# Issue and completion tracking of the final output stores

A Trainium2 kernel in raw Bass, reviewed for correctness before it was run.

## The reference

~~~python
import numpy as np
import jax
import jax.numpy as jnp
def _softmax(x, axis=-1):
    return jax.nn.softmax(x, axis=axis)
def _gelu(x):
    return jax.nn.gelu(x, approximate=True)
def _silu(x):
    return jax.nn.silu(x)
def _sigmoid(x):
    return jax.nn.sigmoid(x)
def _layernorm(x, axis=-1, eps=1e-05):
    m = jnp.mean(x, axis=axis, keepdims=True)
    v = jnp.var(x, axis=axis, keepdims=True)
    return (x - m) / jnp.sqrt(v + eps)
def _scatter_add(tgt, idx, src, axis=0):
    return tgt.at[idx].add(src)
def _segment_sum(src, seg, n):
    return jax.ops.segment_sum(src, seg, n)
kernel_name = 'mk_metaformer_d1_conv_nchw128_r2_5d9802'
def setup_inputs(seed: int=0):
    np.random.seed(seed)
    _w = jnp.asarray
    def _rec_inputs():
        import jax
        import jax.numpy as jnp
        _gk = jax.random.key(seed)
        x = -0.0005207 + 1.001 * jax.random.normal(jax.random.fold_in(_gk, 1), (4, 64, 32, 32), jnp.float32)
        return x
    x = _rec_inputs()
    def _L0_conv_setup():
        import jax, jax.numpy as jnp
        import numpy as np
        KS, STRIDE, PAD, GROUPS = (7, 1, 3, 8)
        def _patches(a, fH, fW):
            cols = []
            for ki in range(KS):
                rows = []
                for kj in range(KS):
                    rows.append(a[:, :, ki:ki + (fH - 1) * STRIDE + 1:STRIDE, kj:kj + (fW - 1) * STRIDE + 1:STRIDE])
                cols.append(jnp.stack(rows, axis=-1))
            return jnp.stack(cols, axis=-2)
        key = jax.random.key(seed)
        ks = jax.random.split(key, 6)
        B, C, H, W = (4, 64, 32, 32)
        O = 64
        rel_size = O // GROUPS // 2
        return {'x': jax.random.normal(ks[0], (B, C, H, W), jnp.float32), 'wq': jax.random.normal(ks[1], (O, C), jnp.float32) * 0.05, 'wk': jax.random.normal(ks[2], (O, C), jnp.float32) * 0.05, 'wv': jax.random.normal(ks[3], (O, C), jnp.float32) * 0.05, 'rel_x': jax.random.normal(ks[4], (rel_size, KS), jnp.float32), 'rel_y': jax.random.normal(ks[5], (O // GROUPS - rel_size, KS), jnp.float32)}
    _L0_conv_all = _L0_conv_setup()
    _L0_conv_in = {k: v for k, v in _L0_conv_all.items() if k in ('wq', 'wk', 'wv', 'rel_x', 'rel_y')}
    del _L0_conv_all
    def _L0_ffn_setup():
        import jax, jax.numpy as jnp
        import numpy as np
        NB, NOPS = (33, 19)
        D, H = (64, 256)
        B, S = (8, 512)
        CARRY_OPS = [0, 1, 2, 10, 11, 12, 13]
        def _build_masks():
            am = np.zeros((NB, NOPS), dtype=bool)
            fm = np.zeros((NB, NOPS), dtype=bool)
            fm[0, :] = True
            for b in range(1, 8):
                am[b, CARRY_OPS] = True
                fm[b, CARRY_OPS] = True
            am[8, [14, 15, 8, 9]] = True
            fm[8, [14, 15, 8, 9]] = True
            for b in range(16, 32):
                fm[b, [3, 4]] = True
            am[32, [10, 11, 12, 13]] = True
            fm[32, [5, 6, 7, 2, 4, 10, 11, 12, 13]] = True
            return (jnp.asarray(am), jnp.asarray(fm))
        key = jax.random.key(seed)
        ks = jax.random.split(key, 9)
        sd = 1.0 / np.sqrt(D)
        sh = 1.0 / np.sqrt(H)
        am, fm = _build_masks()
        return {'x': jax.random.normal(ks[0], (B, S, D), jnp.float32), 'ffn_w1': jax.random.normal(ks[1], (NB, NOPS, D, H), jnp.float32) * sd, 'ffn_b1': jnp.zeros((NB, NOPS, H), jnp.float32), 'ffn_w2': jax.random.normal(ks[2], (NB, NOPS, H, D), jnp.float32) * sh, 'ffn_b2': jnp.zeros((NB, NOPS, D), jnp.float32), 'wq': jax.random.normal(ks[3], (NB, NOPS, D, D), jnp.float32) * sd, 'wk': jax.random.normal(ks[4], (NB, NOPS, D, D), jnp.float32) * sd, 'wv': jax.random.normal(ks[5], (NB, NOPS, D, D), jnp.float32) * sd, 'wo': jax.random.normal(ks[6], (NB, NOPS, D, D), jnp.float32) * sd, 'attn_mask': am, 'ffn_mask': fm}
    _L0_ffn_all = _L0_ffn_setup()
    _L0_ffn_in = {k: v for k, v in _L0_ffn_all.items() if k in ('ffn_w1', 'ffn_b1', 'ffn_w2', 'ffn_b2', 'wq', 'wk', 'wv', 'wo', 'attn_mask', 'ffn_mask')}
    del _L0_ffn_all
    return {'x': x, 'L0_conv_wq': _L0_conv_in['wq'], 'L0_conv_wk': _L0_conv_in['wk'], 'L0_conv_wv': _L0_conv_in['wv'], 'L0_conv_rel_x': _L0_conv_in['rel_x'], 'L0_conv_rel_y': _L0_conv_in['rel_y'], 'L0_ffn_ffn_w1': _L0_ffn_in['ffn_w1'], 'L0_ffn_ffn_b1': _L0_ffn_in['ffn_b1'], 'L0_ffn_ffn_w2': _L0_ffn_in['ffn_w2'], 'L0_ffn_ffn_b2': _L0_ffn_in['ffn_b2'], 'L0_ffn_wq': _L0_ffn_in['wq'], 'L0_ffn_wk': _L0_ffn_in['wk'], 'L0_ffn_wv': _L0_ffn_in['wv'], 'L0_ffn_wo': _L0_ffn_in['wo'], 'L0_ffn_attn_mask': _L0_ffn_in['attn_mask'], 'L0_ffn_ffn_mask': _L0_ffn_in['ffn_mask']}
def reference(x, L0_conv_wq, L0_conv_wk, L0_conv_wv, L0_conv_rel_x, L0_conv_rel_y, L0_ffn_ffn_w1, L0_ffn_ffn_b1, L0_ffn_ffn_w2, L0_ffn_ffn_b2, L0_ffn_wq, L0_ffn_wk, L0_ffn_wv, L0_ffn_wo, L0_ffn_attn_mask, L0_ffn_ffn_mask):
    import jax
    import jax.numpy as jnp
    def _L0_conv_ref(x, wq, wk, wv, rel_x, rel_y):
        import jax, jax.numpy as jnp
        import numpy as np
        KS, STRIDE, PAD, GROUPS = (7, 1, 3, 8)
        def _patches(a, fH, fW):
            cols = []
            for ki in range(KS):
                rows = []
                for kj in range(KS):
                    rows.append(a[:, :, ki:ki + (fH - 1) * STRIDE + 1:STRIDE, kj:kj + (fW - 1) * STRIDE + 1:STRIDE])
                cols.append(jnp.stack(rows, axis=-1))
            return jnp.stack(cols, axis=-2)
        B, C, H, W = x.shape
        O = wq.shape[0]
        rel_size = rel_x.shape[0]
        xp = jnp.pad(x, ((0, 0), (0, 0), (PAD, PAD), (PAD, PAD)))
        pH, pW = (H + 2 * PAD, W + 2 * PAD)
        fH, fW = ((pH - KS) // STRIDE + 1, (pW - KS) // STRIDE + 1)
        q = jnp.einsum('oc,bchw->bohw', wq, xp)
        k = jnp.einsum('oc,bchw->bohw', wk, xp)
        v = jnp.einsum('oc,bchw->bohw', wv, xp)
        h0 = (KS - 1) // 2
        win_q = q[:, :, h0:pH - KS // 2:STRIDE, h0:pW - KS // 2:STRIDE]
        win_q_b = win_q.reshape(B, GROUPS, O // GROUPS, fH, fW)
        qx = win_q_b[:, :, :rel_size]
        qy = win_q_b[:, :, rel_size:]
        bias_x = jnp.einsum('bgxhw,xk->bhwk', qx, rel_x)
        bias_y = jnp.einsum('bgyhw,yk->bhwk', qy, rel_y)
        win_k = _patches(k, fH, fW)
        win_v = _patches(v, fH, fW)
        logits = jnp.einsum('bchw,bchwkl->bhwkl', win_q, win_k)
        logits = logits + bias_x[:, :, :, None, :] + bias_y[:, :, :, :, None]
        attn = jax.nn.softmax(logits.reshape(B, fH, fW, KS * KS), axis=-1)
        attn = attn.reshape(B, fH, fW, KS, KS)
        out = jnp.einsum('bhwkl,bchwkl->bchw', attn, win_v)
        return out
    def _L0_ffn_ref(x, ffn_w1, ffn_b1, ffn_w2, ffn_b2, wq, wk, wv, wo, attn_mask, ffn_mask):
        import jax, jax.numpy as jnp
        import numpy as np
        NB, NOPS = (33, 19)
        D, H = (64, 256)
        B, S = (8, 512)
        CARRY_OPS = [0, 1, 2, 10, 11, 12, 13]
        def _build_masks():
            am = np.zeros((NB, NOPS), dtype=bool)
            fm = np.zeros((NB, NOPS), dtype=bool)
            fm[0, :] = True
            for b in range(1, 8):
                am[b, CARRY_OPS] = True
                fm[b, CARRY_OPS] = True
            am[8, [14, 15, 8, 9]] = True
            fm[8, [14, 15, 8, 9]] = True
            for b in range(16, 32):
                fm[b, [3, 4]] = True
            am[32, [10, 11, 12, 13]] = True
            fm[32, [5, 6, 7, 2, 4, 10, 11, 12, 13]] = True
            return (jnp.asarray(am), jnp.asarray(fm))
        scale = jnp.asarray(1.0 / np.sqrt(D), x.dtype)
        def step(h, p):
            op = jnp.argmax(h[0, 0, :NOPS])
            q = h @ p['wq'][op]
            k = h @ p['wk'][op]
            v = h @ p['wv'][op]
            attn = jax.nn.softmax(jnp.einsum('bqd,bkd->bqk', q, k) * scale, axis=-1)
            y = jnp.einsum('bqk,bkd->bqd', attn, v) @ p['wo'][op]
            h = jnp.where(p['am'][op], y, h)
            z = jax.nn.relu(h @ p['w1'][op] + p['b1'][op]) @ p['w2'][op] + p['b2'][op]
            h = jnp.where(p['fm'][op], z, h)
            return (h, None)
        xs = {'w1': ffn_w1, 'b1': ffn_b1, 'w2': ffn_w2, 'b2': ffn_b2, 'wq': wq, 'wk': wk, 'wv': wv, 'wo': wo, 'am': attn_mask, 'fm': ffn_mask}
        out, _ = jax.lax.scan(step, x, xs)
        return out
    def _gn(v, G=32, eps=1e-05):
        B_, C_, H_, W_ = v.shape
        g = v.reshape(B_, G, C_ // G, H_, W_)
        m = jnp.mean(g, axis=(2, 3, 4), keepdims=True)
        s = jnp.var(g, axis=(2, 3, 4), keepdims=True)
        return ((g - m) / jnp.sqrt(s + eps)).reshape(v.shape)
    def _ln_c(v, eps=1e-06):
        m = jnp.mean(v, axis=1, keepdims=True)
        s = jnp.var(v, axis=1, keepdims=True)
        return (v - m) / jnp.sqrt(s + eps)
    def _ln_t(v, eps=1e-05):
        m = jnp.mean(v, axis=-1, keepdims=True)
        s = jnp.var(v, axis=-1, keepdims=True)
        return (v - m) / jnp.sqrt(s + eps)
    def _to_tokens(v):
        B_, C_, H_, W_ = v.shape
        return v.reshape(B_, C_, H_ * W_).transpose(0, 2, 1)
    def _from_tokens(t, like):
        B_, C_, H_, W_ = like.shape
        return t.transpose(0, 2, 1).reshape(B_, C_, H_, W_)
    x = x + _L0_conv_ref(_ln_c(x), L0_conv_wq, L0_conv_wk, L0_conv_wv, L0_conv_rel_x, L0_conv_rel_y)
    t = _to_tokens(x)
    t = t + _L0_ffn_ref(_ln_t(t), L0_ffn_ffn_w1, L0_ffn_ffn_b1, L0_ffn_ffn_w2, L0_ffn_ffn_b2, L0_ffn_wq, L0_ffn_wk, L0_ffn_wv, L0_ffn_wo, L0_ffn_attn_mask, L0_ffn_ffn_mask)
    x = _from_tokens(t, x)
    return x
_drawn_inputs = setup_inputs
def setup_inputs(seed=0):
    import zlib
    import numpy as np
    out = dict(_drawn_inputs(seed))
    spreads = {'L0_ffn_ffn_b1': (0.0, 0.1), 'L0_ffn_ffn_b2': (0.0, 0.1)}
    factors = {'L0_ffn_wq': 4.493, 'L0_ffn_wk': 5.575}
    for name, (base, spread) in spreads.items():
        noise = np.random.default_rng([zlib.crc32(name.encode()), seed]).standard_normal(out[name].shape)
        drawn = base * np.exp(spread * noise) if base else spread * noise
        out[name] = jnp.asarray(drawn.astype(out[name].dtype))
    for name, factor in factors.items():
        out[name] = (out[name] * factor).astype(out[name].dtype)
    return out
~~~

## The kernel before

This version passed the check below.

Parts that the change does not touch are left out, as marked.

~~~python
from contextlib import ExitStack
import concourse.bass as bass
from concourse import mybir
F32 = mybir.dt.float32
F32R = mybir.dt.float32r
I32 = mybir.dt.int32
U32 = mybir.dt.uint32
U8 = mybir.dt.uint8
ALU = mybir.AluOpType
ACT = mybir.ActivationFunctionType
X = mybir.AxisListType.X
P = 128
C = 64
HH, WW = 32, 32
NPOS = HH * WW
COLS = 2 * NPOS
KS, PAD = 7, 3
HP, WP = HH + 2 * PAD, WW + 2 * PAD
BR, BC = 8, 16
KR, KC = BR + KS - 1, BC + KS - 1
NKEY = KR * KC
NCH, CH = 3, 103
NPAIR = 16
XROW, YROW = 64, 96
TX, TY = 32 + KC - 1, 32 + KR - 1
NB, NOPS, HID = 33, 19, 256
NTILE = 16
NT = 2 * NTILE
NKC = NPOS // P
SCALE = float(C) ** -0.5
LN_C_EPS, LN_T_EPS = 1e-6, 1e-5
VBANK, QKBANK = (4, 5, 6, 0), (1, 2, 3, 7, 4, 5, 6, 0)
ROUNDS = (4, 3, 3)
W2COLS = 2 * C + 2 + 1
def build(nc, x, w_qk, w_q, w_v, bias_tables, key_onehot, masks, ident, mean_mat, spread_mat, iotas,
          attn_mask, ffn_mask, attn_pack, ffn_w1, ffn_pack, out):
    with ExitStack() as ctx:
        def sb(name, shape, dt=F32):
            return ctx.enter_context(nc.sbuf_tensor(name, shape, dt))
        def sem(name):
            return ctx.enter_context(nc.semaphore(name))
        ps = ctx.enter_context(nc.psum_tensor("ps", [P, 8, 512], F32))
        eye = sb("eye", [P, P])
        mean_w = sb("mean_w", [P, P + 2 * 32])
        spread_w = sb("spread_w", [P, 8, P])
        mask_x = sb("mask_x", [P, WW + HH])
        wqk = sb("wqk", [P, 2, P])
        wq_nat = sb("wq_nat", [C, C])
        wv_bd = sb("wv_bd", [P, P])
        rel_tab = sb("rel_tab", [C, TX + TY])
        tabs = sb("tabs", [P, (KC + KR) * 2 * 32])
        gx = tabs[:, 0:KC * 64].rearrange("p (s a r) -> p s a r", a=2, r=32)
        gy = tabs[:, KC * 64:(KC + KR) * 64].rearrange("p (s a r) -> p s a r", a=2, r=32)
        osum = tabs[:, 0:COLS]
        eps_c = sb("eps_c", [P, 2])
        ones_c = sb("ones_c", [P, 1])
        spare = sb("spare", [P, 1])
        x2 = sb("x2", [P, 2, HH, WW])
        xc = sb("xc", [P, COLS])
        sq = sb("sq", [P, COLS])
        h2 = sb("h2", [P, COLS])
        arena = sb("arena", [P, 2 * 2 * NKC * 512])
        n_q, n_k, n_v = 4 * NPOS, 4 * HP * WP, 2 * HP * WP
        q_aug = arena[:, 0:n_q].rearrange("p (a h w) -> p a h w", a=4, w=WW)
        k_aug = arena[:, n_q:n_q + n_k].rearrange("p (a h w) -> p a h w", a=4, w=WP)
        v_pad = arena[:, n_q + n_k:n_q + n_k + n_v].rearrange("p (a h w) -> p a h w", a=2, w=WP)
        prt = arena.rearrange("p (a b c q) -> p a b c q", a=2, b=2, c=NKC)
        q_st = sb("q_st", [P, 2, 2, BR * BC])
        v_st = sb("v_st", [P, 2, NCH * CH])
        v_key = sb("v_key", [P, 2, NCH, P])
        prob = sb("prob", [P, 2, 2, NCH * CH])
        prob_t = sb("prob_t", [P, 2, 2, NCH, P])
        negmax = sb("negmax", [P, 2, 2])
        rowsum = sb("rowsum", [P, 2, 2])
        rinv = sb("rinv", [P, 2, 2])
        masks8 = sb("masks8", [NOPS, 2, NB], U8)
        kinds = sb("kinds", [NOPS, 2, NB])
        iota = sb("iota", [NOPS, NB])
        ahead = sb("ahead", [NOPS, 2, 2 * NB])
        ahead_i = sb("ahead_i", [NOPS, NB + 1], I32)
        table = sb("table", [1, NOPS * (NB + 1)], I32)
        top8 = sb("top8", [1, 8])
        idx8 = sb("idx8", [1, 8], U32)
        wa = sb("wa", [C, 4, C])
        qk_bd = sb("qk_bd", [P, P])
        vo_bd = sb("vo_bd", [P, P])
        h_st = sb("h_st", [P, 2, 2, 2, NPOS], F32R)
        g_st = sb("g_st", [P, 2, 2, NPOS], F32R)
        h_f, g_f = h_st.bitcast(F32), g_st.bitcast(F32)
        vk = sb("vk", [P, 2, NKC, P])
        pr = sb("pr", [P, 2, NPOS])
        w1d = sb("w1d", [P, HID])
        w1_hi = sb("w1_hi", [P, HID], F32R)
        w1_st = sb("w1_st", [P, HID], F32R)
        w2p = sb("w2p", [P, W2COLS])
        hid = xc.rearrange("p (a b) -> p a b", a=4)
        hid2 = sq.rearrange("p (a b) -> p a b", a=4)
        next_steps = nc.dram_tensor("next_steps", (NOPS, NB + 1), I32, kind="Internal").ap()
        names = """x_loaded w_loaded c_loaded m_loaded s_loaded zeroed w_zeroed eps_set
            mean_ready centered squared var_ready std_ready rstd_ready normed
            tab_ready tab_copied qk_ready q_copied k_copied v_ready v_copied bias_ready bias_added
            q_staged v_staged scores_ready negmax_ready exp_done rinv_ready probs_ready
            probs_turned pt_copied v_turned vk_copied pv_done mixed spread_ready
            row_turned dve_step op_max decided passed info_read section_done ffn_done
            table_ready table_spilled table_loaded inv_ready
            aw_loaded fw_loaded fold_ready fold_a fold_d
            g_ready g_high g_low vo_ready vo_copied
            s_ready s_negmax s_exp s_rinv s_prob s_turned s_pt s_pv a_stored
            w1_act w1_dve high_low_act high_low_dve hid_ready relu_act relu_dve hid_down z_ready
            summed stored_0 stored_1""".split()
        S = {n: sem(n) for n in names}
        x_half = [x[2 * h:2 * h + 2].rearrange("b c r w -> c b r w") for h in range(2)]
        o_half = [out[2 * h:2 * h + 2].rearrange("b c r w -> c b (r w)") for h in range(2)]
        x2f = x2.rearrange("p a h w -> p (a h w)")
        block = ctx.enter_context(nc.Block())
        readers = 5
        def routing(eng):
            name = eng.engine.name
            op, entry, step, cur, am, fm, n_att, n_ffn, event = (
                eng.alloc_register(f"{name}_{k}")
                for k in "op entry step cur am fm n_att n_ffn event".split())
            for reg in (n_att, n_ffn, event, cur):
                eng.reg_mov(reg, 0)
            def sections():
                return eng.snap(n_att, min_val=0, max_val=NB) + eng.snap(n_ffn, min_val=0, max_val=NB)
            def load_next():
                eng.wait_ge(S["table_loaded"], 16)
                eng.wait_ge(S["decided"], sections() + 1)
                eng.sem_inc(S["passed"], 1)
                eng.load(op, idx8[0:1, 0:1])
                at = (eng.snap(op, min_val=0, max_val=NOPS - 1) * (NB + 1)
                      + eng.snap(cur, min_val=0, max_val=NB))
                eng.load(entry, table[0:1, bass.ds(at, 1)])
                eng.sem_inc(S["info_read"], 1)
                eng.reg_alu(step, entry, 2, op=ALU.arith_shift_right)
                eng.reg_alu(am, entry, 1, op=ALU.bitwise_and)
                eng.reg_alu(fm, entry, 2, op=ALU.bitwise_and)
                eng.reg_add(cur, step, 1)
            def run_event(attention, feed_forward):
                row = eng.snap(eng.snap(step, min_val=0, max_val=NB - 1) * NOPS
                               + eng.snap(op, min_val=0, max_val=NOPS - 1))
                ev = eng.snap(event, min_val=0, max_val=NB)
                with eng.If(eng.snap(am, min_val=0, max_val=1) > 0):
                    a = eng.snap(n_att, min_val=0, max_val=NB - 1)
                    f = eng.snap(n_ffn, min_val=0, max_val=NB - 1)
                    attention(a, f, ev, row)
                    eng.reg_add(n_att, n_att, 1)
                with eng.If(eng.snap(fm, min_val=0, max_val=2) > 0):
                    a = eng.snap(n_att, min_val=0, max_val=NB)
                    f = eng.snap(n_ffn, min_val=0, max_val=NB - 1)
                    feed_forward(a, f, ev, row)
                    eng.reg_add(n_ffn, n_ffn, 1)
                eng.reg_add(event, event, 1)
                load_next()
            def rounds(counts, attention, feed_forward):
                with eng.Fori(0, counts[0]):
                    with eng.If(eng.snap(step, min_val=0, max_val=NB) < NB):
                        if len(counts) > 1:
                            rounds(counts[1:], attention, feed_forward)
                        else:
                            run_event(attention, feed_forward)
            def run(attention, feed_forward):
                rounds(ROUNDS, attention, feed_forward)
            return load_next, run, sections
        def store_output(eng, h, sections):
            base = eng.snap(4 * eng.snap(sections()))
            for j in range(4):
                eng.wait_ge(S["summed"], base + j + 1)
                eng.sem_inc(S["passed"], 1)
                eng.dma_start(o_half[h][:, j // 2, (j % 2) * 512:(j % 2) * 512 + 512],
                              osum[C * h:C * h + C, j * 512:j * 512 + 512]).then_inc(S[f"stored_{h}"], 16)
            eng.wait_ge(S[f"stored_{h}"], 16 * 4)
        @block.sync
        def _(sp):
            sp.dma_start(x2[0:C], x_half[0]).then_inc(S["x_loaded"], 16)
            sp.dma_start(mean_w[:], mean_mat).then_inc(S["x_loaded"], 16)
            sp.wait_ge(S["w_zeroed"], 1)
            for h in range(2):
                sp.dma_start(wv_bd[C * h:C * h + C, C * h:C * h + C], w_v).then_inc(S["w_loaded"], 16)
            for h in range(2):
                sp.dma_start(wqk[C * h:C * h + C, h, :], w_qk).then_inc(S["w_loaded"], 16)
            sp.dma_start(mask_x[:], masks).then_inc(S["c_loaded"], 16)
            for b in range(4):
                sp.dma_start(k_aug[C:P, b, :, :], key_onehot).then_inc(S["c_loaded"], 16)
            sp.wait_ge(S["table_ready"], 1)
            sp.dma_start(next_steps, ahead_i[:]).then_inc(S["table_spilled"], 16)
            sp.wait_ge(S["table_spilled"], 16)
            sp.dma_start(table[:], next_steps.rearrange("p n -> (p n)").unsqueeze(0)
                         ).then_inc(S["table_loaded"], 16)
            def attention(a, f, ev, row):
                sp.wait_ge(S["fold_d"], a + 1)
                sp.dma_start(wa[:], attn_pack[bass.ds(row, 1)].rearrange("o c k d -> (o c) k d")
                             ).then_inc(S["aw_loaded"], 16)
            def feed_forward(a, f, ev, row):
                sp.wait_ge(S["ffn_done"], f + 1)
                for h in range(2):
                    sp.dma_start(w1d[C * h:C * h + C, :],
                                 ffn_w1[bass.ds(row, 1)].rearrange("o c k -> (o c) k")
                                 ).then_inc(S["fw_loaded"], 16)
                sp.dma_start(w2p[:], ffn_pack[bass.ds(row, 1)].rearrange("o p k -> (o p) k")
                             ).then_inc(S["fw_loaded"], 16)
            load_next, run, sections = routing(sp)
            load_next()
            run(attention, feed_forward)
            store_output(sp, 0, sections)
        @block.gpsimd
        def _(pool):
            nc.gpsimd.memset(ones_c[:], 1.0)
            nc.gpsimd.memset(wqk[:], 0.0)
            nc.gpsimd.memset(wv_bd[:], 0.0).then_inc(S["w_zeroed"], 1)
            nc.gpsimd.memset(gx[:], 0.0)
            nc.gpsimd.memset(gy[:], 0.0)
            nc.gpsimd.memset(k_aug[0:C], 0.0)
            nc.gpsimd.memset(v_pad[:], 0.0)
            nc.gpsimd.memset(v_st[:], 0.0)
            nc.gpsimd.memset(prob[:], 0.0)
            nc.gpsimd.memset(qk_bd[:], 0.0)
            nc.gpsimd.memset(vo_bd[:], 0.0).then_inc(S["zeroed"], 1)
            def stage(b2, hb, xb, p, early=False):
                if early:
                    if xb == 0:
                        pool.wait_ge(S["q_copied"], 8)
                        pool.wait_ge(S["bias_added"], 16)
                        pool.wait_ge(S["v_copied"], 4)
                else:
                    pool.wait_ge(S["scores_ready"], p - 1)
                for h in range(2):
                    src = q_aug[:, bass.ds(2 * h + b2, 1), bass.ds(BR * hb, BR), BC * xb:BC * xb + BC]
                    ins = nc.gpsimd.tensor_tensor(
                        q_st[:, xb, h, :].rearrange("p (a r c) -> p a r c", a=1, c=BC), src,
                        ones_c[:].unsqueeze(2).unsqueeze(3).broadcast_to([P, 1, BR, BC]), ALU.mult)
                ins.then_inc(S["q_staged"], 1)
                if not early:
                    pool.wait_ge(S["v_turned"], p - 1)
                src = v_pad[:, bass.ds(b2, 1), bass.ds(BR * hb, KR), BC * xb:BC * xb + KC]
                nc.gpsimd.tensor_tensor(
                    v_st[:, xb, 0:NKEY].rearrange("p (a r c) -> p a r c", a=1, c=KC), src,
                    ones_c[:].unsqueeze(2).unsqueeze(3).broadcast_to([P, 1, KR, KC]), ALU.mult
                    ).then_inc(S["v_staged"], 1)
            for xb in range(2):
                stage(0, 0, xb, xb, early=True)
            with pool.Fori(1, 8) as r:
                b2 = pool.snap(r // 4)
                hb = pool.snap(r % 4)
                for xb in range(2):
                    stage(b2, hb, xb, 2 * r + xb)
            def add_up(j):
                s = slice(j * 512, j * 512 + 512)
                nc.gpsimd.tensor_tensor(osum[:, s], x2f[:, s], h2[:, s], ALU.add
                                        ).then_inc(S["summed"], 1)
            load_next, run, sections = routing(pool)
            load_next()
            for j in range(4):
                pool.wait_ge(S["normed"], 4 + j + 1)
                add_up(j)
            def attention(a, f, ev, row):
                for j in range(4):
                    pool.wait_ge(S["a_stored"], 4 * a + j + 1)
                    pool.sem_inc(S["passed"], 1)
                    add_up(j)
            def feed_forward(a, f, ev, row):
                for j in range(4):
                    pool.wait_ge(S["z_ready"], 4 * f + j + 1)
                    pool.sem_inc(S["passed"], 1)
                    add_up(j)
            run(attention, feed_forward)
        @block.tensor
        def _(pe):
            def norm(src, k, between=None):
                for j in range(4):
                    nc.tensor.matmul(ps[:, j, :], mean_w[:, 0:P], src[:, j * 512:j * 512 + 512],
                                     start=True, stop=True).then_inc(S["mean_ready"], 1)
                for j in range(4):
                    pe.wait_ge(S["squared"], 4 * k + j + 1)
                    for slot in range(2):
                        s0 = (2 * j + slot) * 256
                        mm = nc.tensor.matmul(ps[32 * j:32 * j + 32, 4, 0:256],
                                              mean_w[:, P + 32 * slot:P + 32 * slot + 32],
                                              sq[:, s0:s0 + 256], start=(slot == 0), stop=(slot == 1))
                mm.then_inc(S["var_ready"], 1)
                if between is not None:
                    between()
                pe.wait_ge(S["s_loaded"], 16)
                pe.wait_ge(S["inv_ready"], k + 1)
                for j in range(4):
                    for slot in range(2):
                        mm = nc.tensor.matmul(ps[:, j, 256 * slot:256 * slot + 256],
                                              spread_w[:, 2 * j + slot, :], sq[:, 0:256],
                                              start=True, stop=True)
                    mm.then_inc(S["spread_ready"], 1)
# ... lines 291 to 400 left out
            turn_row(7, x2f)
            load_next, run, sections = routing(pe)
            norm(x2f, 1, between=load_next)
            def attention(a, f, ev, row):
                pe.wait_ge(S["normed"], 8)
                pe.wait_ge(S["aw_loaded"], 16 * (a + 1))
                pe.sem_inc(S["passed"], 1)
                for h in range(2):
                    nc.tensor.matmul(ps[C * h:C * h + C, 0, 0:C], wa[:, 0, :], wa[:, 1, :],
# ... lines 410 to 412 left out
                mm.then_inc(S["fold_ready"], 1)
                base = pe.snap(NT * a)
                parts = pe.snap(16 * pe.snap(a + f))
                def queries(b2):
# ... lines 417 to 430 left out
                def tile_scores(n):
# ... lines 432 to 435 left out
                    if n >= 2:
                        pe.wait_ge(S["s_exp"], base + n - 1)
                    for c in range(2):
                        for part in range(2):
# ... lines 440 to 443 left out
                def tile_turn(n):
                    pe.wait_ge(S["s_prob"], base + n + 1)
                    if n == 0:
                        pe.wait_ge(S["vo_copied"], 2 * a + 1)
                    else:
                        pe.wait_ge(S["s_pt"], base + n)
                    for c in range(NKC):
                        mm = nc.tensor.transpose(ps[:, 4 + c // 4, (c % 4) * P:(c % 4) * P + P],
                                                 pr[:, n % 2, c * P:c * P + P], eye[:])
                    mm.then_inc(S["s_turned"], 1)
                def mix_chunk(g, c):
                    if c == 0:
                        pe.wait_ge(S["s_pt"], base + 8 * g + 8)
                        if g < 2:
                            pe.wait_ge(S["vo_copied"], 2 * a + 2)
# ... lines 459 to 532 left out
        def _(act):
# ... lines 534 to 610 left out
            def low(parts, t, h):
                act.wait_ge(S["high_low_dve"], parts + 4 * t + 2 + 2 * h)
                s = slice(t % 2 * 512, t % 2 * 512 + 512)
                nc.scalar.copy(h_st[C * (1 - h):C * (1 - h) + C, t // 2, h, 1, s],
                               h_f[C * h:C * h + C, t // 2, h, 1, s]).then_inc(S["high_low_act"], 1)
            load_next, run, sections = routing(act)
            load_next()
            for t in range(2):
# ... lines 619 to 622 left out
                low(0, t, 1)
            def attention(a, f, ev, row):
                base = act.snap(NT * a)
                parts = act.snap(16 * act.snap(a + f))
                def query_high(b2, h):
                    act.wait_ge(S["g_ready"], 2 * a + b2 + 1)
                    nc.scalar.copy(g_st[C * h:C * h + C, b2, h, :],
                                   ps[C * h:C * h + C, 2 + 4 * b2:4 + 4 * b2, :]
                                   ).then_inc(S["g_high"], 1)
                def copy_values(b2):
                    act.wait_ge(S["vo_ready"], 2 * a + b2 + 1)
                    nc.scalar.copy(vk[:, b2, :, :],
                                   ps[:, 4 + 2 * b2:6 + 2 * b2, :].rearrange("p b (c d) -> p (b c) d", c=4)
                                   ).then_inc(S["vo_copied"], 1)
                def exps(n):
                    act.wait_ge(S["s_negmax"], base + n + 1)
                    if n >= 2:
                        act.wait_ge(S["s_turned"], base + n - 1)
                    nc.scalar.activation(pr[:, n % 2, :], ps[:, 2 * (n % 2):2 * (n % 2) + 2, :],
                                         ACT.Exp, bias=negmax[:, 0, n % 2:n % 2 + 1],
                                         accum_out=rowsum[:, 0, n % 2:n % 2 + 1]
                                         ).then_inc(S["s_exp"], 1)
                act.wait_ge(S["fold_ready"], a + 1)
                for h in range(2):
                    ins = nc.scalar.mul(qk_bd[C * h:C * h + C, C * h:C * h + C],
                                        ps[C * h:C * h + C, 0, 0:C], SCALE)
                ins.then_inc(S["fold_a"], 1)
                query_high(0, 0)
                query_high(0, 1)
                exps(0)
                copy_values(0)
                def next_high(t, h):
                    act.wait_ge(S["a_stored"], 4 * a + t + 1)
                    high(t, h)
                between = {1: lambda: query_high(1, 0), 2: lambda: query_high(1, 1),
                           3: lambda: high(2, 0), 4: lambda: high(2, 1), 5: lambda: copy_values(1),
                           6: lambda: low(parts, 2, 0), 7: lambda: low(parts, 2, 1),
                           8: lambda: high(3, 0), 9: lambda: high(3, 1),
                           10: lambda: low(parts, 3, 0), 11: lambda: low(parts, 3, 1),
                           18: lambda: next_high(0, 0), 19: lambda: next_high(0, 1),
                           20: lambda: low(parts + 16, 0, 0), 21: lambda: low(parts + 16, 0, 1),
                           26: lambda: next_high(1, 0), 27: lambda: next_high(1, 1),
                           28: lambda: low(parts + 16, 1, 0), 29: lambda: low(parts + 16, 1, 1)}
                for n in range(NT):
                    if n + 1 < NT:
                        exps(n + 1)
                    act.wait_ge(S["s_turned"], base + n + 1)
                    if n % 8 == 0 and n >= 16:
                        act.wait_ge(S["s_pv"], 4 * a + n // 8 - 1)
                    q0 = (n // 2 % 4) * P
                    nc.scalar.copy(prt[:, n // 8 % 2, n % 2, :, q0:q0 + P],
                                   ps[:, 4:6, :].rearrange("p b (c q) -> p (b c) q", c=4)
                                   ).then_inc(S["s_pt"], 1)
                    if n in between:
                        between[n]()
            def feed_forward(a, f, ev, row):
                act.wait_ge(S["normed"], 8)
                act.wait_ge(S["fw_loaded"], 48 * (f + 1))
                nc.scalar.copy(w1_st[0:C, :], w1d[0:C, :]).then_inc(S["w1_act"], 1)
                parts = act.snap(16 * act.snap(a + f))
                def relu(t, h):
                    dst = hid if t % 2 == 0 else hid2
                    act.wait_ge(S["hid_ready"], 8 * f + 2 * t + h + 1)
                    if t >= 2:
                        act.wait_ge(S["hid_down"], 4 * f + t - 1)
                    nc.scalar.activation(dst[:, 2 * h, :], ps[:, 2 * h, :], ACT.Relu,
                                         bias=w2p[:, 2 * C:2 * C + 1]).then_inc(S["relu_act"], 1)
                for t in range(2):
                    relu(t, 0)
                    if t == 0:
                        act.wait_ge(S["section_done"], a + f + 1)
                    high(t + 2, 0)
                    high(t + 2, 1)
                    low(parts, t + 2, 0)
                    relu(t, 1)
                    low(parts, t + 2, 1)
                for t in range(2):
                    relu(t + 2, 0)
                    relu(t + 2, 1)
                    act.wait_ge(S["z_ready"], 4 * f + t + 1)
                    high(t, 0)
                    high(t, 1)
                    low(parts + 16, t, 0)
                    low(parts + 16, t, 1)
            run(attention, feed_forward)
            store_output(act, 1, sections)
        @block.vector
        def _(dve):
            nc.vector.memset(eps_c[:, 0:1], LN_C_EPS)
            nc.vector.memset(eps_c[:, 1:2], LN_T_EPS).then_inc(S["eps_set"], 1)
            dve.sem_inc(S["fold_d"], 1)
            dve.sem_inc(S["ffn_done"], 1)
            dve.wait_ge(S["x_loaded"], 48)
            def make_table():
                steps = [0]
                def step(ins):
                    steps[0] += 1
                    ins.then_inc(S["dve_step"], 1)
                    dve.wait_ge(S["dve_step"], steps[0])
                dve.wait_ge(S["m_loaded"], 48)
                step(nc.vector.memset(ahead[:], 4.0 * NB))
                step(nc.vector.tensor_copy(kinds[:], masks8[:]))
                step(nc.vector.scalar_tensor_tensor(kinds[:, 0, :], kinds[:, 1, :], 2.0, kinds[:, 0, :],
                                                    ALU.mult, ALU.add))
                step(nc.vector.tensor_scalar(kinds[:, 1, :], kinds[:, 0, :], 0.0, 4.0 * NB,
                                             ALU.is_equal, ALU.mult))
                step(nc.vector.tensor_tensor(kinds[:, 0, :], kinds[:, 0, :], iota[:], ALU.add))
                step(nc.vector.tensor_tensor(ahead[:, 0, 0:NB], kinds[:, 0, :], kinds[:, 1, :], ALU.max))
                by, at = 1, 0
                while by < NB:
                    step(nc.vector.tensor_tensor(ahead[:, 1 - at, 0:NB], ahead[:, at, 0:NB],
                                                 ahead[:, at, by:by + NB], ALU.min))
                    by, at = 2 * by, 1 - at
                nc.vector.tensor_copy(ahead_i[:], ahead[:, at, 0:NB + 1]).then_inc(S["table_ready"], 1)
            def norm(src, k, between=None, after=None):
                for j in range(4):
                    s = slice(j * 512, j * 512 + 512)
                    dve.wait_ge(S["mean_ready"], 4 * k + j + 1)
                    nc.vector.tensor_tensor(xc[:, s], src[:, s], ps[:, j, :], ALU.subtract
                                            ).then_inc(S["centered"], 1)
                if between is not None:
                    between()
                dve.wait_ge(S["std_ready"], k + 1)
                nc.vector.reciprocal(sq[:, 0:256], sq[:, 0:256]).then_inc(S["inv_ready"], 1)
                for j in range(4):
                    s = slice(j * 512, j * 512 + 512)
                    dve.wait_ge(S["spread_ready"], 4 * k + j + 1)
                    nc.vector.tensor_tensor(h2[:, s], xc[:, s], ps[:, j, :], ALU.mult
                                            ).then_inc(S["normed"], 1)
                    if after is not None:
                        after(j)
            norm(x2f, 0, make_table)
            dve.wait_ge(S["zeroed"], 1)
            for j in range(4):
                for h in range(2):
                    dve.wait_ge(S["qk_ready"], 2 * j + h + 1)
                    r0 = PAD + 16 * (j % 2)
                    nc.vector.tensor_copy(k_aug[0:C, 2 * h + j // 2, r0:r0 + 16, PAD:PAD + WW],
                                          ps[C:P, QKBANK[2 * j + h], :].rearrange("p (r w) -> p r w", w=WW)
                                          ).then_inc(S["k_copied"], 1)
            dve.wait_ge(S["c_loaded"], 16 * 6)
            for k in range(8):
                dve.wait_ge(S["bias_ready"], k + 1)
                for h in range(2):
                    rows = slice(32 * h, 32 * h + 32)
                    if k < 4:
                        bank, dst0 = QKBANK[k], XROW
                        dst = q_aug[dst0:dst0 + 32, 2 * h:2 * h + 2, :, 8 * k:8 * k + 8].rearrange(
                            "p a r w -> p w a r")
                        got = ps[rows, bank, :].rearrange("p (w a r) -> p w a r", w=8, a=2)
                        mask = mask_x[rows, 8 * k:8 * k + 8]
                        shape = [32, 8, 2, HH]
                    else:
                        bank, r0, dst0 = QKBANK[k], 8 * (k - 4), YROW
                        dst = q_aug[dst0:dst0 + 32, 2 * h:2 * h + 2, r0:r0 + 8, :].rearrange(
                            "p a r w -> p r a w")
                        got = ps[rows, bank, :].rearrange("p (r a w) -> p r a w", r=8, a=2)
                        mask = mask_x[rows, WW + r0:WW + r0 + 8]
                        shape = [32, 8, 2, WW]
                    nc.vector.tensor_tensor(dst, got, mask.unsqueeze(2).unsqueeze(3).broadcast_to(shape),
                                            ALU.add).then_inc(S["bias_added"], 1)
            def maxima(pp, p):
                dve.wait_ge(S["scores_ready"], p + 1)
                nc.vector.tensor_reduce(negmax[:, pp, :], ps[:, 2 * pp:2 * pp + 2, 0:NKEY], X, ALU.max,
                                        negate=True).then_inc(S["negmax_ready"], 1)
            def normalise(pp, p):
                dve.wait_ge(S["exp_done"], p + 1)
                nc.vector.reciprocal(rinv[:, pp, :], rowsum[:, pp, :]).then_inc(S["rinv_ready"], 1)
                dve.wait_ge(S["rinv_ready"], p + 1)
                for h in range(2):
                    ins = nc.vector.tensor_scalar(prob[:, pp, h, 0:NKEY], prob[:, pp, h, 0:NKEY],
# ... lines 794 to 834 left out
            def decide(n, bank, ev=None):
                dve.wait_ge(S["row_turned"], n + 1)
                if ev is not None:
                    dve.wait_ge(S["info_read"], readers * ev + readers)
                dve.sem_inc(S["passed"], 1)
                nc.vector.max(top8[:], ps[0:1, bank, 0:NOPS]).then_inc(S["op_max"], 1)
                dve.wait_ge(S["op_max"], n + 1)
                dve.sem_inc(S["passed"], 1)
                nc.vector.max_index(idx8[:], top8[:], ps[0:1, bank, 0:NOPS]).then_inc(S["decided"], 1)
            def high_low(parts, t, h):
# ... lines 845 to 856 left out
            decide(0, 7)
            load_next, run, sections = routing(dve)
            norm(x2f, 1, between=load_next, after=first_parts)
            dve.wait_ge(S["normed"], 8)
            dve.sem_inc(S["section_done"], 1)
            high_low(0, 1, 0)
            high_low(0, 1, 1)
            def attention(a, f, ev, row):
                base = dve.snap(NT * a)
                parts = dve.snap(16 * dve.snap(a + f))
                def query_low(b2, h):
# ... lines 868 to 872 left out
                def maxima(n):
                    dve.wait_ge(S["s_ready"], base + n + 1)
                    nc.vector.tensor_reduce(negmax[:, 0, n % 2:n % 2 + 1],
                                            ps[:, 2 * (n % 2):2 * (n % 2) + 2, :],
                                            mybir.AxisListType.XY, ALU.max, negate=True
                                            ).then_inc(S["s_negmax"], 1)
                def normalise(n):
                    dve.wait_ge(S["s_exp"], base + n + 1)
                    nc.vector.reciprocal(rinv[:, 0, n % 2:n % 2 + 1], rowsum[:, 0, n % 2:n % 2 + 1]
                                         ).then_inc(S["s_rinv"], 1)
                    dve.wait_ge(S["s_rinv"], base + n + 1)
                    nc.vector.tensor_scalar(pr[:, n % 2, :], pr[:, n % 2, :],
                                            rinv[:, 0, n % 2:n % 2 + 1], None, ALU.mult
                                            ).then_inc(S["s_prob"], 1)
                def store(g):
                    dve.wait_ge(S["s_pv"], 4 * a + g + 1)
                    dve.wait_ge(S["summed"], 4 * dve.snap(a + f) + g + 1)
                    nc.vector.tensor_copy(h2[:, g * 512:g * 512 + 512], ps[:, 6 + g % 2, :]
                                          ).then_inc(S["a_stored"], 1)
# ... lines 892 to 918 left out
                dve.wait_ge(S["a_stored"], 4 * a + 4)
                dve.sem_inc(S["section_done"], 1)
            def feed_forward(a, f, ev, row):
                dve.wait_ge(S["fw_loaded"], 48 * (f + 1))
# ... lines 923 to 933 left out
                def store(t):
                    dve.wait_ge(S["hid_down"], 4 * f + t + 1)
                    dve.wait_ge(S["summed"], 4 * dve.snap(a + f) + t + 1)
                    nc.vector.tensor_scalar(h2[:, t * 512:t * 512 + 512], ps[:, 4 + t % 3, :],
                                            w2p[:, 2 * C + 2:2 * C + 3], None, ALU.add
# ... lines 939 to 955 left out
                dve.wait_ge(S["z_ready"], 4 * f + 4)
                dve.sem_inc(S["ffn_done"], 1)
                dve.sem_inc(S["section_done"], 1)
            run(attention, feed_forward)
def constants():
# ... lines 961 to 985 left out
    iotas = np.tile(4.0 * np.arange(NB, dtype=np.float32), (NOPS, 1))
    return key_onehot, masks, ident, mean_mat, spread_mat, iotas
def kernel(x, L0_conv_wq, L0_conv_wk, L0_conv_wv, L0_conv_rel_x, L0_conv_rel_y,
# ... lines 989 to 1029 left out
    handles = {k: nc.dram_tensor(f"in_{k}", a.shape, mybir.dt.from_np(a.dtype), kind="ExternalInput").ap()
               for k, a in arrays.items()}
    out = nc.dram_tensor("out", x.shape, F32, kind="ExternalOutput").ap()
# ... lines 1033 to 1036 left out
~~~

## The change

After the last routed section, the result in `osum` has to reach the output tensor in DRAM. This version has the sync engine issue all eight stores. For each of the four 512-column chunks it waits once for the matching `summed` count, then sends both partition halves. All eight transfers raise one semaphore, `stored`, and the sync engine waits for the full total. The activation engine ends after its last section and no longer takes part in the stores.

~~~diff
--- before.py
+++ after.py
@@ -106,9 +106,9 @@
             aw_loaded fw_loaded fold_ready fold_a fold_d
             g_ready g_high g_low vo_ready vo_copied
             s_ready s_negmax s_exp s_rinv s_prob s_turned s_pt s_pv a_stored
             w1_act w1_dve high_low_act high_low_dve hid_ready relu_act relu_dve hid_down z_ready
-            summed stored_0 stored_1""".split()
+            summed stored""".split()
         S = {n: sem(n) for n in names}
         x_half = [x[2 * h:2 * h + 2].rearrange("b c r w -> c b r w") for h in range(2)]
         o_half = [out[2 * h:2 * h + 2].rearrange("b c r w -> c b (r w)") for h in range(2)]
         x2f = x2.rearrange("p a h w -> p (a h w)")
@@ -161,16 +161,8 @@
                             run_event(attention, feed_forward)
             def run(attention, feed_forward):
                 rounds(ROUNDS, attention, feed_forward)
             return load_next, run, sections
-        def store_output(eng, h, sections):
-            base = eng.snap(4 * eng.snap(sections()))
-            for j in range(4):
-                eng.wait_ge(S["summed"], base + j + 1)
-                eng.sem_inc(S["passed"], 1)
-                eng.dma_start(o_half[h][:, j // 2, (j % 2) * 512:(j % 2) * 512 + 512],
-                              osum[C * h:C * h + C, j * 512:j * 512 + 512]).then_inc(S[f"stored_{h}"], 16)
-            eng.wait_ge(S[f"stored_{h}"], 16 * 4)
         @block.sync
         def _(sp):
             sp.dma_start(x2[0:C], x_half[0]).then_inc(S["x_loaded"], 16)
             sp.dma_start(mean_w[:], mean_mat).then_inc(S["x_loaded"], 16)
@@ -201,9 +193,16 @@
                              ).then_inc(S["fw_loaded"], 16)
             load_next, run, sections = routing(sp)
             load_next()
             run(attention, feed_forward)
-            store_output(sp, 0, sections)
+            base = sp.snap(4 * sp.snap(sections()))
+            for j in range(4):
+                sp.wait_ge(S["summed"], base + j + 1)
+                sp.sem_inc(S["passed"], 1)
+                for h in range(2):
+                    sp.dma_start(o_half[h][:, j // 2, (j % 2) * 512:(j % 2) * 512 + 512],
+                                 osum[C * h:C * h + C, j * 512:j * 512 + 512]).then_inc(S["stored"], 16)
+            sp.wait_ge(S["stored"], 16 * 8)
         @block.gpsimd
         def _(pool):
             nc.gpsimd.memset(ones_c[:], 1.0)
             nc.gpsimd.memset(wqk[:], 0.0)
@@ -704,9 +703,8 @@
                     high(t, 1)
                     low(parts + 16, t, 0)
                     low(parts + 16, t, 1)
             run(attention, feed_forward)
-            store_output(act, 1, sections)
         @block.vector
         def _(dve):
             nc.vector.memset(eps_c[:, 0:1], LN_C_EPS)
             nc.vector.memset(eps_c[:, 1:2], LN_T_EPS).then_inc(S["eps_set"], 1)
~~~

## The check

The check is the build for the chip, then a run in the instruction-level simulator with its race detector on. The run must end, and the outputs must be finite and agree with the reference within bounds. The ways it can end:

A. it passes
B. a data race: two accesses to the same memory (SBUF, PSUM or DRAM) that nothing orders, a PSUM bank conflict among them
C. a semaphore race: a wait that different increments can meet, or an increment or clear that is not ordered with a wait and can change what the wait sees
D. deadlock or hang: instructions wait on each other for ever, whether the build finds the cycle, the simulator stops, or the run times out
E. NaN or inf turns up in an output or on the way
F. wrong values: finite, but they differ from the reference by more than the check allows
G. a read of memory that was never written or still holds another tile's data, or an access out of bounds
H. the build refuses the kernel: no space, an operand or instruction that the hardware rules do not allow, or a check of the builder such as low-precision accumulation
I. the chip stops the program with an error

## The review, before the run

**Source data, `osum`.** It is written by the pool engine in `add_up(j)`, which covers all 128 partitions of one chunk: `nc.gpsimd.tensor_tensor(osum[:, s], ...).then_inc(S["summed"], 1)`. One wait per chunk therefore covers both halves.
- Pool adds four counts after the second norm and four per section, so the total is 4·(sections+1).
- SP waits for `base + j + 1` with `base = 4 * sections()`. That value is met only by the final section's `add_up(j)`, or by the initial one if there were no sections.
- With 3 sections, base is 12 and the waits are 13 to 16. The last section's four adds raise exactly 13 to 16.
- No write to chunk j of `osum` follows that count, so a store cannot meet a later add.
- `summed` has a single writing engine, in program order, so no other increment can satisfy these waits.

**The second store of each chunk.** It has no wait of its own. It sits in SP's program order behind `sp.wait_ge(S["summed"], base + j + 1)` and is issued after it. The order pool write → `summed` → SP wait → both DMAs holds.

**Completion, `stored`.** There are 4 chunks × 2 halves = 8 DMAs at 16 each, giving 128. The only wait is `sp.wait_ge(S["stored"], 16 * 8)`. The Trainium skill's DMA page warns that intermediate values of a semaphore shared by DMAs in flight do not say which data landed. Here nothing waits for an intermediate value, and 128 needs every increment. `c_loaded` is already used this way, with six loads and a wait of `16 * 6`. The semaphore is new, starts at 0 and is used once, outside every loop.

**Destinations.** `o_half[h]` takes batches 2h and 2h+1. `j // 2` picks the batch and `(j % 2) * 512` the half plane. The eight regions are disjoint and cover the whole output. Source and destination are both [64, 512] F32. Partition starts are 0 and 64, as before. There is no cast.

**The activation engine.** It loses its `summed` waits, four stores and the `stored_1` wait.
- No engine waited on `stored_0` or `stored_1`, and both names occurred only in the removed helper and the name list.
- ACT still executes `load_next` in each event, so `info_read` still gets five increments and `readers = 5` holds for `decide`.
- ACT's code now ends with `run(...)`, as the pool and vector blocks already do.
- `passed` gets fewer increments. In the code shown it is only incremented, never waited for.
- ACT's last speculative `high`/`low` writes go to `h_st`, not to `osum`. The removed tail did not protect any buffer from them.

**Deadlock.** SP reaches the stores after its own `run`. The adds they wait for need `a_stored` or `z_ready` from the vector engine, and none of that needs SP again once the last weight loads are issued. ACT finishing early withholds nothing. SP keeps the program alive until all 128 counts have arrived, including the half formerly guarded by ACT.

**Build.** There is one semaphore fewer, and SP's register arithmetic is the same `snap(4 * snap(sections()))`. `base`, `j` and `h` are local to SP's function; the closures that need `h` bind their own. Each store has 64 rows of 2 KiB, so eight of them are far below the limit of 65,535 descriptors per engine.

**Numerics and initialisation.** No arithmetic changes. `osum` is fully written by the four adds before the first store.

**Least trusted place.** It is the second DMA of each chunk, which relies on the preceding wait without one of its own, together with the shared `stored` count. SP's program order and the all-or-nothing total of 128 close both.

Chances: A 95%, B 1%, C 1.5%, D 1%, E 0.2%, F 0.5%, G 0.2%, H 0.5%, I 0.1%.

Forecast: A.

## The result

The version passed the check.

## Which parts matter

Each of these was run through the same check:

- the change without its part at lines 165 to 172 (from `def store_output(eng, h, sections):`) of the kernel before: passed the check

## Why

The check passed, so the task is to say what holds the new store sequence together. Two things carry it: the wait on `summed` that guards the reads of `osum`, and the total on `stored` that guards the end.

**Reading `osum`.** The pool engine is its only writer in the lines shown that run after the routing starts. `add_up(j)` writes all 128 partitions of one chunk and then raises `summed` by one. It runs four times on the second norm's chunks, each as it becomes ready, and four times in each section. With S sections the last section's adds bring the count to 4·S+1 through 4·S+4. SP computes `base = sp.snap(4 * sp.snap(sections()))` after `run`, and waits for `base + j + 1`. For S = 3 these are 13, 14, 15 and 16, which only the last four adds reach. No add to chunk j follows, so the stores read final data.

A small slip would have broken this. A wait for `base + j` asks for 12 at chunk 0 when S = 3. That is met when the second section's last add is done, while the third section's `add_up(0)` may still have to write the chunk. Nothing in the lines shown would then order the store and that add. This variant was not run.

**The second half of each chunk.** One wait now precedes two transfers. That is enough because `osum[:, s]` in the add spans both partition halves, and both `sp.dma_start` calls stand after the wait in the program of one engine. Had the pool raised `summed` once per half, the wait would have had to cover both increments, or the second store would have needed a wait of its own.

**Completion.** The inner loop issues 4 × 2 transfers, each raising `stored` by 16, so 128 in all. The wait is `sp.wait_ge(S["stored"], 16 * 8)`, which cannot be met until every increment has landed. No intermediate value is waited on. Carrying over the old `16 * 4` would have been the natural slip: increments from different transfers in flight could add up to 64 with none of the eight known to be complete. That was not run either.

**The engine that lost its tail.** The activation engine used to wait for `summed`, send four stores and wait for `stored_1`. Nothing else in the code shown waited on `stored_1`, and ACT never raised `summed`, which the pool engine raises in the code shown. ACT still runs `load_next` in each event, so `info_read` still receives five increments per event and `readers = 5` remains true. `passed` gets fewer increments, and no line shown waits on it.

**Destinations.** `o_half[h]` selects the batch pair, `j // 2` the batch within it and `(j % 2) * 512` the half plane. The eight regions do not overlap and together cover the output, so the eight stores need no order among themselves.

**What the run with a part left out shows.** Keeping the old `store_output` definition while the rest of the change stands also passed. Nothing calls it then, so its references to `stored_0` and `stored_1` are never evaluated. This shows that the presence of the uncalled helper does not change the outcome of the check. It says nothing about the wait values, the shared semaphore or ACT's removed tail, because that run does not vary those.

The evidence does not settle how many sections the checked inputs produce, nor whether the new form is faster or slower.

## On a chip

The pass says nothing about the time of issuing all eight stores from SP; the Trainium skill's DMA page says that transfers from SP and ACT share the same 16 DMA engines and that a second issuer saves only issue time, which is usually small. That page also says that all data has landed only once the full increment has arrived, which the wait for 128 asks for. No chip run is shown.

## The review in hindsight

The forecast was right. The step that decided it was the count: four adds per section plus four at the start, so "the waits are 13 to 16" for three sections and only the last section's adds meet them. The second deciding step was to multiply out the shared semaphore, 8 × 16 = 128 against `16 * 8`, and to see that no smaller value is waited on. The check that `info_read` keeps its five increments closed one risk of taking work away from ACT.

One sentence is wrong as written: "No engine waited on `stored_0` or `stored_1`". The removed helper did wait on them, with `eng.wait_ge(S[f"stored_{h}"], 16 * 4)`, once from SP and once from ACT. What holds is that nothing outside the helper waited on them. The conclusion is unaffected, since the new wait for 128 covers both former waits.

## What to carry to other kernels

When one wait comes to guard several transfers, check that the producer's single increment covers every region they read. When an engine loses work, list the semaphores it raised and look for any remaining wait that counted on it.
